# A change to a kernel

A Trainium2 kernel in raw Bass for eight cores. Each change is traced through the code before it is run; then its result is given, and at the end why.

## The inputs

The reference program's inputs, by name, type and shape, before any split over the cores:

~~~text
x: float32 [16, 128, 256]
ctx_512: float32 [16, 128, 64]
L0_xattn_Wc: float32 [256, 256]
L0_xattn_bc: float32 [256]
L0_ffn_gate_w: float32 [8, 256]
L0_ffn_w1: float32 [8, 256, 176]
L0_ffn_w3: float32 [8, 256, 176]
L0_ffn_w2: float32 [8, 176, 256]
L0_ffn_sw1: float32 [256, 352]
L0_ffn_sw3: float32 [256, 352]
L0_ffn_sw2: float32 [352, 256]
L1_ffn_router_w: float32 [256, 32]
L1_ffn_router_bias: float32 [32]
L1_ffn_w_gate: float32 [32, 256, 128]
L1_ffn_w_up: float32 [32, 256, 128]
L1_ffn_w_down: float32 [32, 128, 256]
L1_ffn_sw_gate: float32 [256, 256]
L1_ffn_sw_up: float32 [256, 256]
L1_ffn_sw_down: float32 [256, 256]
L2_xattn_Wq: float32 [256, 256]
L2_xattn_Wkv_expand: float32 [512, 64]
L2_xattn_Wout: float32 [256, 256]
L2_ffn_w_gate_up: float32 [2048, 256]
L2_ffn_w_proj: float32 [256, 1024]
L3_ffn_gate_w: float32 [8, 256]
L3_ffn_gate_bias: float32 [8]
L3_ffn_shared_gw: float32 [704, 256]
L3_ffn_shared_dw: float32 [256, 352]
L3_ffn_up_w: float32 [8, 352, 256]
L3_ffn_down_w: float32 [8, 256, 176]
~~~

## The kernel

This version passes the check below. Parts that the changes do not touch are left out, as marked.

~~~python
from collections import namedtuple
from contextlib import ExitStack
import numpy as np
import concourse.bass as bass
from concourse import mybir
from concourse.alu_op_type import AluOpType as ALU
F32 = mybir.dt.float32
F32R = mybir.dt.float32r
BF16 = mybir.dt.bfloat16
ACT = mybir.ActivationFunctionType
AX = mybir.AxisListType.X
CORES = 8
P = 128
NT = 2
T = NT * P
D = 256
KD = D // P
CD = 64
UNITS = 2 * NT
# ... lines 20 to 23 left out
ROUTED_SCALE = 2.5
BANK = 512
class Attention:
    def __init__(self, name, index, d, ng, own_kv, src, to_x, stats, keys, step):
        self.name, self.index, self.d, self.ng, self.slot = name, index, d, ng, P // ng
        self.own_kv = own_kv
        self.src, self.to_x = src, to_x
        self.stats = stats
        self.keys = keys
        self.rows = 3 * d
# ... lines 34 to 36 left out
        self.unit, self.step = UNITS * index, step
ATT = {
# ... lines 39 to 43 left out
def order(ng):
    res = [("T", 0, 0), ("K", 3, 0), ("F", 0, 0), ("F", 0, 1), ("T", 1, 0), ("K", 1, 0)]
# ... lines 46 to 60 left out
def with_others(stages, others, start, every=1):
    res = []
# ... lines 63 to 66 left out
def with_quant(stages, chunks, start):
# ... lines 68 to 70 left out
    at = [start + round(j * (len(stages) - 1 - start) / n) for j in range(n)]
    res = []
# ... lines 73 to 79 left out
N_GU = KD * 2 * 8 * P
# ... lines 81 to 92 left out
EI = 176
SHARED = 2 * EI
HIDDEN = SHARED + 8 * EI
NB8 = -(-HIDDEN // P)
HPAD = NB8 * P
NB32 = 34
NBQ = 8
W_UP, W_DOWN, W_C = KD * P, 2 * KD * P, 2 * KD * P + D
class Experts:
    def __init__(self, blocks, step, w, stats, route):
        self.n, self.step, self.w, self.stats, self.route = blocks, step, w, stats, route
F0 = Experts(NB8, 0, 0, 1, 0)
F1 = Experts(NB32, NB8, NB8, 3, 1)
F2 = Experts(NBQ, NB8 + NB32, None, 5, None)
F3 = Experts(NB8, NB8 + NB32 + NBQ, NB8 + NB32, 7, 2)
FFN = {"F0": F0, "F1": F1, "F2": F2, "F3": F3}
NW = 2 * NB8 + NB32
IDLE_START, IDLE_KEYS, IDLE_ATT = 9, 3, 18
IDLE_TURN = {"F0": 13, "F1": 6, "wq": 13, "F2": 13, "F3": 6}
# ... lines 112 to 118 stand in the diff
LW_C = sum(LIN_N[k] * LIN_K[k] for k in LIN_N)
TURNS = ["wc", "F0", "F1", "wq", "wout", "F2", "F3"]
TURN_LN = {"F0": 1, "F1": 3, "wq": 4, "F2": 5, "F3": 7}
PRODUCTS = ["wc", "F0", "F1", "wq", "wout", "F3"]
ROUTER = {"F0": "gate0", "F1": "router1", "F3": "gate3"}
FIRST_TILE_EARLY = ("F1", "F3")
KEYS1_AT = 3
KEYS2_AT = 4
KEYS2_UNITS = range(KEYS2_AT + 4, KEYS2_AT + 4 + 3 * UNITS, 3)
SEMAPHORES = (
# ... lines 129 to 138 stand in the diff
QUANT_AT = {F0: (range(KEYS1_AT, KEYS1_AT + 2 * TQ_F0, 2), 0),
            F1: (range(KEYS2_UNITS[-1] + 3, KEYS2_UNITS[-1] + 3 + 4 * TQ_F1, 4), TQ_F0 + TQ_A1)}
QUANT_STEPS = (("Qa", 0), ("Qg", 2), ("Qs", 2), ("Qw", 3), ("Qk", 3), ("Qd", 4), ("Qo", 5))
def ge(eng, semaphore, value):
    if value > 0:
        eng.wait_ge(semaphore, value)
def build(nc, x, ctx, lw, bias_c, bias_r, bias_g, wb, qw, out):
    stack = ExitStack()
    with stack:
        def sb(name, shape, dt=F32, where=stack):
            return where.enter_context(nc.sbuf_tensor(name, shape, dt))
        X = sb("X", [P, NT, D])
# ... lines 151 to 153 left out
        XT = sb("XT", [P, 2, KD, T], F32R)
# ... lines 155 to 158 left out
        IDENT = sb("IDENT", [P, P])
# ... lines 160 to 167 left out
        BG = sb("BG", [P, 8])
        ST6 = sb("ST6", [P, NT, 6])
        MV = sb("MV", [P, NT, 2])
        VE = sb("VE", [P, NT])
# ... lines 172 to 178 stand in the diff
        RI = sb("RI", [P, NT])
        RD = sb("RD", [P, 2, 16])
        ON = sb("ON", [P, 2, P])
        QX = sb("QX", [P, UNITS, BANK], F32R)
        KS1 = {"A1": sb("KS1_A1", [P, UNITS, 4 * P], F32R)}
        VU = {"A1": sb("VU_A1", [P, UNITS, 4, 36])}
        WQ = sb("WQ", [P, N_GU + NBQ * D], F32R)
# ... lines 186 to 190 left out
            KS1["A0"] = sb("KS1_A0", [P, UNITS, 2 * P], F32R, first_keys)
            VU["A0"] = sb("VU_A0", [P, UNITS, 2, 34], F32, first_keys)
        KS2 = sb("KS2", [P, UNITS, 4, 2, P], F32R)
        VU["A2"] = sb("VU_A2", [P, UNITS, 8, 34])
        with ExitStack() as att_stack:
            QXT1 = sb("QXT1", [P, 2, BANK], F32R, att_stack)
            QXT2 = sb("QXT2", [P, 2, BANK], F32R, att_stack)
# ... lines 198 to 212 stand in the diff
        def step_of(idx):
            return idx if idx < F3.w else idx + NBQ
        def turn_at(name):
            return NT * TURNS.index(name)
        def turn_bank(name, t):
            return B[(6 if name in FFN else 0) + t]
        def xn_at(name):
            return NT * list(TURN_LN).index(name)
        def mm_at(name):
            return sum(1 if p in FFN else NT for p in PRODUCTS[:PRODUCTS.index(name)])
# ... lines 223 to 229 stand in the diff
            return S.wlo, idx + 1 - sum(1 for i in LOW_BY_DVE if i < idx)
        def tokens(t):
            return bass.ts(t, P)
        def slots(view, a):
# ... lines 234 to 239 left out
        def quant_stages(f, i):
            if f not in QUANT_AT:
                return []
            steps, first = QUANT_AT[f]
# ... lines 244 to 248 left out
        def _(sp):
            sp.dma_start(X[:, 0], x[0]).then_inc(S.ld_x0, 16)
            sp.dma_start(CTX[:], ctx.rearrange("b p d -> p b d")).then_inc(S.ld_c, 16)
            sp.dma_start(X[:, 1], x[1]).then_inc(S.ld_x1, 16)
            def weights(idx):
                if idx >= RAW:
                    sp.wait_ge(*low_done(idx - RAW))
                sp.dma_start(WS[:, idx % RAW], wb[idx]).then_inc(WSEM[idx % RAW], 16)
            def quant_load(c):
                ge(sp, S.q_w, c - 1)
                sp.dma_start(QA[:, c % 2], qw[:, bass.ts(c, TQ_C)]).then_inc((S.ld_q0, S.ld_q1)[c % 2], 16)
            for idx in range(RAW):
                weights(idx)
            sp.dma_start(LWRAW[:], lw).then_inc(S.ld_lw, 16)
            for dst, src in ((BC, bias_c), (BR, bias_r), (BG, bias_g)):
                n = src.shape[0]
                sp.dma_start(dst[:], src.rearrange("(a n) -> a n", a=1).to_broadcast([P, n])).then_inc(S.ld_b, 16)
            for idx in range(RAW, NW):
                weights(idx)
                if idx == FIRST_SPLIT - 1:
                    sp.wait_ge(S.lwl, 1)
                    quant_load(0)
                    quant_load(1)
                for c in range(2, N_TQ):
# ... lines 273 to 277 left out
                    elif before < BEFORE_A2:
                        after = F1.w + QUANT_AT[F1][0][before - TQ_F0 - TQ_A1] + 3 + AHEAD + RAW
                    else:
                        after = F1.w + F1.n - 1 + AHEAD + RAW
# ... lines 282 to 288 stand in the diff
        @block.gpsimd
        def _(pool):
            made = [0]
            def const(ins):
                ins.then_inc(S.const, 1)
                made[0] += 1
                pool.wait_ge(S.const, made[0])
            def identity():
                const(nc.gpsimd.memset(IDENT[:], 0.0))
                nc.gpsimd.affine_select(out=IDENT[:], in_=IDENT[:], compare_op=ALU.not_equal, fill=1.0, base=0,
                                        pattern=[[-1, P]], channel_multiplier=1).then_inc(S.ident, 1)
                const(nc.gpsimd.memset(HALF[:], -0.5))
            def causal_masks():
                for n, (held, of_query, of_key) in enumerate(((KK, 1, -1), (AO, -1, 1))):
# ... lines 303 to 305 left out
                    nc.gpsimd.affine_select(out=view, in_=view, compare_op=ALU.is_ge, fill=NEG, base=0,
                                            pattern=[[0, 4], [of_key, P]], channel_multiplier=of_query).then_inc(S.mask, 1)
# ... lines 308 to 322 left out
            def own_values_zero():
                a = ATT["A2"]
                pool.wait_ge(S.o, UNITS)
# ... lines 326 to 331 left out
            def own_keys(n):
                a, b, u, k = ATT["A2"], n // 2, n % 2, n % 2
                src, dst = heads(KK[:, b, bass.ts(u, P)], a), slots(KU[:, k], a)
                if n == 0:
                    pool.wait_ge(S.kt, 2)
                    pool.wait_ge(S.kv_mm, NT)
                    nc.gpsimd.memset(KU[:].bitcast(F32), -1.0).then_inc(S.pad, 1)
                    pool.wait_ge(S.pad, 4)
                pool.wait_ge(S.kv_out, b + 1)
                ge(pool, S.ku_t, n - 1)
                nc.gpsimd.tensor_copy(dst[:, :, :, 0:a.d], src)
                nc.gpsimd.tensor_copy(dst[:, :, :, a.d:2 * a.d], src).then_inc(S.ku_hi, 1)
                pool.wait_ge(S.ku_hi, n + 1)
                nc.gpsimd.tensor_tensor(dst[:, :, :, 2 * a.d:3 * a.d], src, dst[:, :, :, 0:a.d].bitcast(F32),
                                        ALU.subtract).then_inc(S.ku, 1)
            def query_pads(a):
                ge(pool, S.rq, a.unit)
                for n in range(UNITS):
                    last = nc.gpsimd.memset(slots(QX[:, n], a)[:, :, :, a.rows:].bitcast(F32), 0.0)
                last.then_inc(S.qpad, 1)
            def split_low(idx):
# ... lines 353 to 362 stand in the diff
                    pool.wait_ge(S.q_k, c + 1)
                    pool.wait_ge(S.q_w, c + 1)
                    nc.gpsimd.tensor_tensor(QS[:, k], QK[:, k], QW[:, k], ALU.subtract).then_inc(S.q_d, 1)
                    pool.wait_ge(S.q_d, c + 1)
                    nc.gpsimd.tensor_tensor(QK[:, k], QW[:, k], QS[:, k], ALU.add).then_inc(S.q_r, 1)
            def group_ones():
                nc.gpsimd.memset(GROUP[:], 0.0).then_inc(S.group, 1)
                for g in range(P // TQ_G):
# ... lines 371 to 380 stand in the diff
                            own_keys(KEYS2_UNITS.index(i))
            identity()
            query_pads(ATT["A0"])
            zero_keys("A0")
# ... lines 385 to 391 left out
            nc.gpsimd.tensor_tensor(LW[:, 1], LWRAW[:], LW[:, 0].bitcast(F32), ALU.subtract).then_inc(S.lwl, 1)
            pool.wait_ge(S.ld_b, 3 * 16)
            pool.wait_ge(S.qh, UNITS)
            for t in range(NT):
                nc.gpsimd.tensor_tensor(X[:, t], X[:, t], BC[:], ALU.add).then_inc(S.wcb, 1)
# ... lines 397 to 409 stand in the diff
                quant(stage, c)
                if (stage, c) == ("O", 1):
                    root(3, 0)
            root(3, 1)
            experts(F1)
            query_pads(ATT["A2"])
            for t in range(NT):
                root(4, t)
            for stage, c, _ in ORDER["A2"]:
# ... lines 419 to 424 stand in the diff
            query_pads(ATT["A3"])
            for t in range(NT):
# ... lines 427 to 433 stand in the diff
            def split_high(idx):
                act.wait_ge(WSEM[idx % RAW], 16 * (idx // RAW + 1))
                if idx >= RING:
                    act.wait_ge(S.dn, step_of(idx - RING) + 1)
                nc.scalar.copy(WH[:, idx % RING], WS[:, idx % RAW]).then_inc(S.whi, 1)
# ... lines 439 to 447 left out
            def first_silu():
                act.wait_ge(S.ones, 1)
                nc.scalar.activation(ONE_SILU[:], ONES[:], ACT.Silu)
            def high(name):
                for t in range(NT):
                    act.wait_ge(S.ln_t, turn_at(name) + t + 1)
                    nc.scalar.copy(XT[:, 0, :, tokens(t)], turn_bank(name, t)[:, 0:D].rearrange("p (c q) -> p c q", c=KD)).then_inc(S.ln_hi, 1)
            def query_high(a, xbase, n):
                b, u = n // 2, n % 2
                if n == 0:
                    act.wait_ge(S.qpad, a.index + 1)
# ... lines 459 to 461 left out
                else:
                    act.wait_ge(S.ln_out, out_at("wq") + b + 1)
                    src = AO[:, b, bass.ts(u, P)]
                nc.scalar.copy(slots(QX[:, n], a)[:, :, :, 2 * a.d:3 * a.d], heads(src, a)).then_inc(S.qhi, 1)
# ... lines 466 to 479 left out
            def attention(a, xbase=None):
# ... lines 481 to 483 left out
                for stage, n, s in ORDER[a.name]:
# ... lines 485 to 509 left out
                    if stage == "L":
                        act.wait_ge(S.ld_lw, 16)
                        nc.scalar.copy(LW[:, 0], LWRAW[:]).then_inc(S.lwh, 1)
                    if stage == "M":
                        act.wait_ge(S.mask, 2)
                        nc.scalar.copy((MQ, MK)[n][:], (KK, AO)[n][:].rearrange("p t d -> p (t d)")).then_inc(S.mask, 1)
            def exponentials(f):
                if f is F0:
                    act.wait_ge(S.re, 1)
                    nc.scalar.activation(R8[1][:], R8[0][:], ACT.Exp).then_inc(S.ep, 1)
                else:
                    act.wait_ge(S.ln_out, out_at("F1" if f is F1 else "F3") + 1)
                    n = 32 if f is F1 else 8
                    nc.scalar.activation((RT if f is F1 else R8)[0][:], LG[:, :, 0:n], ACT.Exp).then_inc(S.ep, 1)
            def own_keys(at):
                if at == 0:
                    act.wait_ge(S.kv_t, 1)
                    nc.scalar.copy(XTC[:, 0], B[6][0:CD, 0:T]).then_inc(S.kv_hi, 1)
                if at == 3:
                    a = ATT["A2"]
                    act.wait_ge(S.vu, 3)
                    for t in range(NT):
                        act.wait_ge(S.kv_mm, t + 1)
                        of_v = B[6 + t][:, D:].rearrange("p (u g j d) -> p u g j d", u=2, g=a.ng, j=4)
                        for u in range(2):
                            for g in range(a.ng):
                                c = g * (a.d + 1)
                                nc.scalar.copy(VU["A2"][:, 2 * t + u, 4 * g:4 * g + 4, c:c + a.d], of_v[:, u, g])
                        nc.scalar.copy(KK[:, t], B[6 + t][:, 0:D]).then_inc(S.kv_out, 1)
                if at + KEYS2_AT - 4 in KEYS2_UNITS:
                    n = KEYS2_UNITS.index(at + KEYS2_AT - 4)
                    act.wait_ge(S.ku_t, n + 1)
                    act.wait_ge(S.pad, 3)
                    a = ATT["A2"]
                    for g in range(a.ng):
                        row = slice(g * a.slot, (g + 1) * a.slot)
                        last = nc.scalar.copy(KS2[row, n, :, g], B[6 + n % 2][row].rearrange("p (j k) -> p j k", j=4))
                    last.then_inc(S.k2own, 1)
            def experts(f):
                def silu(i):
                    n = f.step + i
                    act.wait_ge(S.gate, n + 1)
                    ge(act, S.mul, n - 2)
# ... lines 553 to 573 stand in the diff
                    for stage, c in quant_stages(f, i):
# ... lines 575 to 582 stand in the diff
            high("wc")
# ... lines 584 to 594 stand in the diff
            high("F2")
            experts(F2)
            attention(ATT["A3"], 2 * UNITS)
            high("F3")
# ... lines 599 to 601 left out
        def _(dve):
            linked = [0]
            def link(ins):
                ins.then_inc(S.chain, 1)
                linked[0] += 1
                dve.wait_ge(S.chain, linked[0])
            def stats(k, t):
                n = NT * k + t
                nc.vector.bn_stats(ST6[:, t], X[:, t]).then_inc(S.bn, 1)
                dve.wait_ge(S.bn, n + 1)
                nc.vector.bn_aggr(MV[:, t], ST6[:, t]).then_inc(S.ag, 1)
                dve.wait_ge(S.ag, n + 1)
                nc.vector.tensor_scalar(VE[:, t:t + 1], MV[:, t, 1:2], LN_EPS, None, ALU.add).then_inc(S.ve, 1)
            def normalise(k, t, cols, signal):
                dve.wait_ge(S.rs, NT * k + t + 1)
                nc.vector.tensor_scalar(XN[:, t, cols], X[:, t, cols], MV[:, t, 0:1], RS[:, t:t + 1],
                                        ALU.subtract, ALU.mult).then_inc(signal, 1)
            def keys(name):
# ... lines 620 to 627 left out
                nc.vector.tensor_tensor(kx[:, :, 2 * a.d:3 * a.d], of_ctx, kx[:, :, 0:a.d].bitcast(F32),
                                        ALU.subtract).then_inc(S.kx, 1)
            def turn(name):
# ... lines 631 to 633 left out
                for t in range(NT):
# ... lines 635 to 637 left out
                    hi = XT[:, 0, :, tokens(t)]
                    nc.vector.tensor_tensor(XT[:, 1, :, tokens(t)], turn_bank(name, t)[:, 0:D].rearrange("p (c q) -> p c q", c=KD),
                                            hi.bitcast(F32), ALU.subtract).then_inc(S.ln_lo, 1)
            def product(name, stats_of=None):
                for t in range(NT):
                    dve.wait_ge(S.ln_mm, mm_at(name) + t + 1)
                    got = B[2 + t][:, 0:D]
# ... lines 645 to 652 left out
            def logits(f):
# ... lines 654 to 657 left out
                got = B[5][:, 0:NT * n].rearrange("p (t n) -> p t n", t=NT)
                nc.vector.tensor_scalar(LG[:, :, 0:n], got, 1.0 if f is F0 else -1.0, None, ALU.mult).then_inc(S.ln_out, 1)
                if f is F0:
                    dve.wait_ge(S.ln_out, out_at(name) + 1)
# ... lines 662 to 680 left out
            def route_of_8(f, part):
                r0, r1, r5 = R8[0][:], R8[1][:], R8[5][:]
                soft = f is F0
                if part == 0:
                    logits(f)
                    if soft:
                        of_all = LG[:, :, 0:8]
                        link(nc.vector.tensor_reduce(R1[:], of_all, AX, ALU.max))
                        nc.vector.tensor_tensor(r0, of_all, R1[:].unsqueeze(2).to_broadcast([P, NT, 8]),
                                                ALU.subtract).then_inc(S.re, 1)
                if part == 1:
                    dve.wait_ge(S.ep, f.route + 1)
                    if soft:
                        total = share(r1, 8)
                        link(nc.vector.tensor_tensor(r0, r1, total, ALU.mult))
                    else:
                        inverse_of_one_more(r0)
                        link(nc.vector.tensor_tensor(r1, r0, BG[:].unsqueeze(1).to_broadcast([P, NT, 8]), ALU.add))
                    largest(r0 if soft else r1, 2)
                if part == 2:
# ... lines 701 to 718 stand in the diff
                four = biased.rearrange("p t (g i) -> p t g i", i=4)
                if part == 0:
                    logits(f)
                if part == 1:
                    dve.wait_ge(S.ep, f.route + 1)
# ... lines 724 to 741 left out
                if part == 4:
                    link(nc.vector.tensor_scalar(masked, masked, 0.0, None, ALU.add))
                    largest(masked, 8)
                    mark(masked, biased, masked)
                if part == 5:
# ... lines 747 to 753 stand in the diff
                if a.src == "x":
                    normalise(a.stats, b, cols, S.axn)
                    src = heads(XN[:, b, cols], a)
                    nc.vector.tensor_scalar(qx[:, :, :, 0:a.d], heads(X[:, b, cols], a), MV[:, b, 0:1], RS[:, b:b + 1],
                                            ALU.subtract, ALU.mult).then_inc(S.qh, 1)
                else:
                    src = heads(AO[:, b, cols], a)
                    dve.wait_ge(S.ln_out, out_at("wq") + b + 1)
                    nc.vector.tensor_copy(qx[:, :, :, 0:a.d], src).then_inc(S.qh, 1)
                dve.wait_ge(S.qh, a.unit + n + 1)
                nc.vector.tensor_tensor(qx[:, :, :, a.d:2 * a.d], src, qx[:, :, :, 0:a.d].bitcast(F32),
                                        ALU.subtract).then_inc(S.qlo, 1)
            def quant(stage, c, bank):
                k = c % 2
                if stage == "Qs":
                    dve.wait_ge(S.q_sum, c + 1)
                    ge(dve, S.q_r, c - 1)
                    nc.vector.tensor_scalar(QS[:, k], bank[:], 1.0 / TQ_G, 1e-8, ALU.mult, ALU.max).then_inc(S.q_s, 1)
                if stage == "Qk":
# ... lines 773 to 778 left out
                    nc.vector.tensor_tensor(QK[:, k], QK[:, k], QG[:, k], ALU.mult).then_inc(S.q_k, 1)
                if stage == "Qd":
                    dve.wait_ge(S.q_k, c + 1)
                    dve.wait_ge(S.q_w, c + 1)
                    nc.vector.tensor_tensor(QS[:, k], QK[:, k], QW[:, k], ALU.subtract).then_inc(S.q_d, 1)
                    dve.wait_ge(S.q_d, c + 1)
                    nc.vector.tensor_tensor(QK[:, k], QW[:, k], QS[:, k], ALU.add).then_inc(S.q_r, 1)
            def attention(a, to_stats=None):
                dve.wait_ge(S.qpad, a.index + 1)
# ... lines 788 to 790 left out
                for stage, n, s in ORDER[a.name]:
# ... lines 792 to 801 left out
                    if stage == "O":
                        b, cols = n // 2, bass.ts(n % 2, P)
                        if a.to_x and n == 2:
                            dve.wait_ge(S.qhi, a.unit + 2)
# ... lines 806 to 808 left out
                        got = bank[:, 0:4 * a.m].rearrange("p (j g c) -> p j g c", j=4, g=a.ng)
                        rd = RD[:, n % 2, 0:4 * a.ng].rearrange("p (j g) -> p j g", j=4)
                        nc.vector.reciprocal(rd, got[:, :, :, a.d]).then_inc(S.rd, 1)
                        dve.wait_ge(S.rd, u0 + 1)
                        dst = ON[:, n % 2] if a.to_x else AO[:, b, cols]
                        done = nc.vector.tensor_tensor(heads(dst, a), got[:, :, :, 0:a.d],
                                                       rd.unsqueeze(3).to_broadcast([P, 4, a.ng, a.d]), ALU.mult)
                        if a.to_x:
                            done.then_inc(S.on, 1)
                            dve.wait_ge(S.on, on + n + 1)
                            done = nc.vector.tensor_tensor(X[:, b, cols], X[:, b, cols], ON[:, n % 2], ALU.add)
                        done.then_inc(S.o, 1)
# ... lines 821 to 825 left out
                    if stage == "W":
                        dve.wait_ge(S.whi, n + 1)
                        nc.vector.tensor_tensor(WL[:, n % RING], WS[:, n % RAW], WH[:, n % RING].bitcast(F32),
                                                ALU.subtract).then_inc(S.wlo_dve, 1)
            def own_keys():
# ... lines 831 to 898 stand in the diff
                    for t in range(NT):
# ... lines 900 to 912 stand in the diff
                        stats(to_stats, t)
            nc.vector.memset(XT[:, 0].bitcast(F32), 1.0)
            nc.vector.memset(ONES[:], 1.0).then_inc(S.ones, 1)
            for t in range(NT):
# ... lines 917 to 933 left out
            turn("F2")
            experts(F2, 6)
            attention(ATT["A3"], 7)
            turn("F3")
# ... lines 938 to 947 stand in the diff
            def keys(name, bank):
                j = key_index(name)
                pe.wait_ge(S.kx, j + 1)
                for n in range(UNITS):
                    last = nc.tensor.transpose(bank[:, tokens(n)], KX[:, tokens(n)].bitcast(F32), IDENT[:])
                last.then_inc(S.kt, 1)
            def turn(name):
                for t in range(NT):
# ... lines 956 to 960 left out
                    else:
                        a = ATT["A0" if name == "wc" else "A2"]
                        pe.wait_ge(S.o, a.unit + 2 * t + 2)
# ... lines 964 to 969 left out
            def router(name):
                n, at = LIN_N[ROUTER[name]], LIN_AT[ROUTER[name]]
                for t in range(NT):
                    res = B[5][:, bass.ts(t, n)]
                    for part in range(2):
                        pe.wait_ge((S.ln_hi, S.ln_lo)[part], turn_at(name) + t + 1)
# ... lines 976 to 982 left out
            def product(name):
                pe.wait_ge(S.lwl, 1)
                n = LIN_N[name]
                for t in range(NT):
                    pe.wait_ge(S.ln_lo, turn_at(name) + t + 1)
                    res = B[2 + t][:, 0:n]
# ... lines 989 to 997 left out
            def attention(a):
                def turned(stage, n):
# ... lines 1000 to 1044 left out
                for stage, n, s in ORDER[a.name]:
# ... lines 1046 to 1054 left out
                    elif stage == "S":
                        pe.wait_ge(S.q2, a.unit + n + 1)
# ... lines 1057 to 1065 left out
                    elif stage == "O":
                        bank = turned("O", n)
                        pe.wait_ge(S.ot, a.unit + n + 1)
# ... lines 1069 to 1071 left out
            def own_keys(at):
                if at == 0:
                    for t in range(NT):
                        last = nc.tensor.transpose(B[6][0:CD, tokens(t)], CTX[:, t], IDENT[:])
                    last.then_inc(S.kv_t, 1)
                if at == 2:
                    pe.wait_ge(S.kv_lo, 1)
                    w = bass.ds(LIN_AT["wkv"], LIN_N["wkv"])
                    for t in range(NT):
                        three(B[6 + t][:], XTC[:, 0, tokens(t)], XTC[:, 1, tokens(t)], LW[0:CD, 0, w],
                              LW[0:CD, 1, w]).then_inc(S.kv_mm, 1)
                if at + KEYS2_AT - 3 in KEYS2_UNITS:
                    n = KEYS2_UNITS.index(at + KEYS2_AT - 3)
                    pe.wait_ge(S.ku, n + 1)
                    pe.wait_ge(S.kv_out, NT)
                    ge(pe, S.k2own, n - 1)
                    for j in range(4):
                        last = nc.tensor.transpose(B[6 + n % 2][:, tokens(j)], KU[:, n % 2, tokens(j)].bitcast(F32), IDENT[:])
                    last.then_inc(S.ku_t, 1)
            def experts(name):
                f = FFN[name]
                def gate_up(i):
                    n = f.step + i
                    if f is F2:
                        pe.wait_ge(S.q_out, N_TQ)
# ... lines 1097 to 1106 stand in the diff
                            for c in range(KD):
                                x, first, final = XT[:, part, c], part == 0 and c == 0, part == 1 and c == KD - 1
                                if f is F2:
                                    w = WQ[:, bass.ts((2 * c + side) * NBQ + i, P)]
                                    last = nc.tensor.matmul(bank[:, 0:T], w, x, start=first, stop=final)
                                    continue
                                at = bass.ds(side * W_UP + c * P, P)
                                last = nc.tensor.matmul(bank[:, 0:T], WH[:, k, at], x, start=first, stop=final)
# ... lines 1115 to 1133 stand in the diff
                            res, w = B[6 + t][:, 0:D], WQ[:, bass.ds(N_GU + i * D, D)]
                            nc.tensor.matmul(res, hi, w, start=i == 0, stop=False)
                            last = nc.tensor.matmul(res, lo, w, start=False, stop=i == f.n - 1)
# ... lines 1137 to 1146 stand in the diff
                    for t in range(NT):
                        last = nc.tensor.matmul(B[4 + t][:, 0:2], SQ[:, i % 2, tokens(t)], ONES[:], start=i == 0, stop=i == f.n - 1)
                    last.then_inc(S.ss, 1)
                if f is F2:
                    keep_clock(2, B[1], IDENTR[:], KS1["A1"][:, 0])
# ... lines 1152 to 1163 stand in the diff
                        if stage == "Qs":
                            if f is F0:
                                pe.wait_ge(S.k2, 2)
                            else:
                                pe.wait_ge(S.k2own, UNITS)
# ... lines 1169 to 1172 left out
            pe.wait_ge(S.ones, 1)
# ... lines 1174 to 1201 left out
def _blocks(gate, up, down):
    n = -(-gate.shape[1] // P)
    res = np.zeros((n, P, W_C), np.float32)
# ... lines 1205 to 1208 left out
    for at, w in ((0, gate), (W_UP, up)):
# ... lines 1210 to 1215 left out
def layout(i):
# ... lines 1217 to 1227 left out
    w0 = _blocks(cat([i["L0_ffn_sw1"], _wide(i["L0_ffn_w1"])], 1), cat([i["L0_ffn_sw3"], _wide(i["L0_ffn_w3"])], 1),
                 cat([i["L0_ffn_sw2"], i["L0_ffn_w2"].reshape(-1, D)]))
    w1 = _blocks(cat([i["L1_ffn_sw_gate"], _wide(i["L1_ffn_w_gate"])], 1), cat([i["L1_ffn_sw_up"], _wide(i["L1_ffn_w_up"])], 1),
                 cat([i["L1_ffn_sw_down"], i["L1_ffn_w_down"].reshape(-1, D)]))
    e3, s3 = i["L3_ffn_up_w"].transpose(0, 2, 1), i["L3_ffn_shared_gw"].T
    w3 = _blocks(cat([s3[:, SHARED:], _wide(e3[:, :, 0:EI])], 1), cat([s3[:, 0:SHARED], _wide(e3[:, :, EI:])], 1),
# ... lines 1234 to 1250 left out
~~~

## The check

Each version is built for the chip and then run in the instruction-level simulator with its race detector on. The run must end, and the outputs must be finite and agree with the reference within bounds. A version can fail by a data race, a semaphore race, a deadlock, NaN or inf, wrong values, a read of memory that it has not written, or a refusal by the build. The simulator fills memory that was never written with NaN and refuses most reads of bytes that still belong to an earlier tile. The race detector takes semaphore waits and drains, with what follows from them, as order. Queue order serves between TensorE's matmuls and transposes, except in the row-tile case below; on another engine it does not order a compute instruction's write after an earlier compute instruction's read, whatever the distance. It also counts as data races, when nothing orders them, two engines on one PSUM bank and 32-partition quadrant, reads included; two matmuls from different row tiles of one tiling mode into one bank and quadrant; and two Pool instructions in which different Q7 cores both read or both write the same 16 partitions, the cores being counted from each operand's start partition. A wait on an engine's compute instruction covers its earlier compute instructions. Most reads of SBUF or PSUM bytes last written under another tensor's name are refused, padding included.

## Change 1, to the kernel above

~~~diff
--- before.py
+++ after.py
@@ -112,7 +112,10 @@
 RAW, RING = 4, 8
 LAG = 3
 AHEAD = RING - LAG - 1
+HALF_E = 32
+TURN_AT = 3
 FIRST_SPLIT = 6
+EARLY = 4
 LIN_N = {"gate0": 8, "wc": 256, "router1": 32, "wq": 256, "wkv": 512, "wout": 256, "gate3": 8}
 LIN_K = {k: 1 if k == "wkv" else KD for k in LIN_N}
 LIN_AT = {k: sum(LIN_N[j] * LIN_K[j] for j in list(LIN_N)[:i]) for i, k in enumerate(LIN_N)}
@@ -129,10 +132,10 @@
     "ld_x0 ld_x1 ld_c ld_b ld_lw st_out0 st_out1 const ident mask pad lwh lwl chain "
     "bn ag ve rs ep "
     "ln_xn ln_t ln_hi ln_lo ln_mm ln_out wcb "
-    "re wgt wgx wgx_shared "
+    "re wgt wts wtt wtk sel sw "
     "kx kt k2 vu kv_t kv_hi kv_lo kv_mm kv_out ku_hi ku ku_t k2own "
     "axn qh qhi qlo tq q1 f mx rq q2 st ex pv ot tb rd on o qpad "
-    "w0 w1 w2 w3 whi wlo wlo_dve gate gu sil mul av wb ah al dn y ones sq ss ms rms acc "
+    "w0 w1 w2 w3 whi wlo wlo_dve gate gu sil mul wb ah al dn ones sq ss ms rms acc "
     "ld_q0 ld_q1 group q_w q_g q_a q_sum q_s q_k q_d q_r q_out"
 ).split()
 Semaphores = namedtuple("Semaphores", SEMAPHORES)
@@ -172,7 +175,10 @@
         RS = sb("RS", [P, NT])
         HALF = sb("HALF", [P, NT])
         LG = sb("LG", [P, NT, 32])
-        WGT = sb("WGT", [P, NT, 32])
+        WTS = sb("WTS", [P, NT, 2 * HALF_E], F32R)
+        WT = sb("WT", [2 * HALF_E, T], F32R)
+        SEL8 = sb("SEL8", [2 * HALF_E, HPAD], F32R)
+        SEL32 = sb("SEL32", [2 * HALF_E, HALF_E], F32R)
         RT = [sb(f"RT{i}", [P, NT, 32]) for i in range(3)]
         R8 = [sb(f"R8_{i}", [P, NT, 8]) for i in range(6)]
         R1 = sb("R1", [P, NT])
@@ -198,15 +204,14 @@
             EX = sb("EX", [P, 4, BANK], F32, att_stack)
             OT = sb("OT", [P, 2, BANK], F32, att_stack)
         SIL = sb("SIL", [P, 3, T])
-        AV = sb("AV", [P, 3, T])
         AH = sb("AH", [P, 3, T], F32R)
         AL = sb("AL", [P, 3, T], F32R)
-        WGX = sb("WGX", [P, NT, HPAD])
+        SQ = sb("SQ", [P, 2, T])
+        sb("UNUSED", [P, 10 * BANK - 11 * T])
         with ExitStack() as lw_stack:
             LWRAW = sb("LWRAW", [P, LW_C], F32, lw_stack)
         QA = sb("QA", [P, 2, TQ_C])
         QW, QG, QU, QS, QK = (sb(f"Q{n}", [P, 2, TQ_C], BF16) for n in "WGUSK")
-        SQ = sb("SQ", [P, 2, T])
         B = [stack.enter_context(nc.psum_tensor(f"B{i}", [P, BANK], F32)) for i in range(8)]
         S = Semaphores(*(stack.enter_context(nc.semaphore(n)) for n in SEMAPHORES))
         WSEM = (S.w0, S.w1, S.w2, S.w3)
@@ -223,7 +228,13 @@
         def out_at(name):
             return mm_at(name)
         def routed_at(f, i):
-            return max(0, i - 2) + (NB8 - 2 if f is F3 else 0)
+            return max(0, i - 2) + {F0: 0, F1: NB8 - 2, F2: 0, F3: NB8 + NB32 - 4}[f]
+        def routed(f):
+            return f in (F0, F1, F3)
+        def down_bank(f, t):
+            return B[5][:, bass.ts(t, D)] if f is F1 else B[6 + t][:, 0:D]
+        def hidden(n):
+            return B[2 + n % 2][:, T:2 * T]
         def low_done(idx):
             if idx in LOW_BY_DVE:
                 return S.wlo_dve, LOW_BY_DVE.index(idx) + 1
@@ -282,7 +293,7 @@
                     if idx == after:
                         quant_load(c)
             for t in range(NT):
-                sp.wait_ge(S.acc, 2 * NT + t + 1)
+                sp.wait_ge(S.acc, 3 * NT + t + 1)
                 sp.dma_start(out[t], X[:, t]).then_inc((S.st_out0, S.st_out1)[t], 16)
             sp.wait_ge(S.st_out0, 16)
             sp.wait_ge(S.st_out1, 16)
@@ -353,10 +364,22 @@
                 pool.wait_ge(S.whi, idx + 1)
                 nc.gpsimd.tensor_tensor(WL[:, idx % RING], WS[:, idx % RAW], WH[:, idx % RING].bitcast(F32),
                                         ALU.subtract).then_inc(S.wlo, 1)
-            def weight_columns_shared(attention):
-                pool.wait_ge(S.o, attention.unit + UNITS)
-                nc.gpsimd.memset(WGX[:, :, 2 * P:SHARED], 1.0)
-                nc.gpsimd.memset(WGX[:, :, HIDDEN:], 1.0).then_inc(S.wgx_shared, 1)
+            def whose_hidden():
+                for half in range(2):
+                    rows = slice(half * HALF_E, (half + 1) * HALF_E)
+                    const(nc.gpsimd.memset(SEL8[rows].bitcast(F32), 1.0))
+                    const(nc.gpsimd.affine_select(out=SEL8[rows], in_=SEL8[rows].bitcast(F32), compare_op=ALU.is_ge, fill=0.0, base=0,
+                                                  pattern=[[1, HPAD]], channel_multiplier=-EI))
+                    nc.gpsimd.affine_select(out=SEL8[rows], in_=SEL8[rows].bitcast(F32), compare_op=ALU.is_ge, fill=0.0, base=EI - 1,
+                                            pattern=[[-1, HPAD]], channel_multiplier=EI).then_inc(S.sel, 1)
+                    const(nc.gpsimd.memset(SEL32[rows].bitcast(F32), 0.0))
+                    nc.gpsimd.affine_select(out=SEL32[rows], in_=SEL32[rows].bitcast(F32), compare_op=ALU.not_equal, fill=1.0, base=0,
+                                            pattern=[[-1, HALF_E]], channel_multiplier=1).then_inc(S.sel, 1)
+                    pool.wait_ge(S.sel, 2 * half + 2)
+            def shared_weights(turned):
+                ge(pool, S.wtt, turned)
+                const(nc.gpsimd.memset(WTS[:].bitcast(F32), 0.0))
+                nc.gpsimd.memset(WTS[:, :, 0:2].bitcast(F32), 1.0).then_inc(S.wts, 1)
             def quant(stage, c):
                 if stage == "Qk":
                     k = c % 2
@@ -371,10 +394,13 @@
                     pool.wait_ge(S.group, g + 1)
                     nc.gpsimd.memset(GROUP[bass.ts(g, TQ_G), bass.ts(g, TQ_G)], 1.0).then_inc(S.group, 1)
                 pool.wait_ge(S.group, 1 + P // TQ_G)
+            def early(f):
+                for i in range(EARLY):
+                    split_low(f.w + AHEAD + i)
             def experts(f):
                 for i in range(f.n):
                     ahead = f.w + i + AHEAD
-                    if FIRST_SPLIT <= ahead < NW:
+                    if FIRST_SPLIT <= ahead < NW and not (f is not F0 and i < EARLY):
                         split_low(ahead)
                     if f is F1:
                         if i in KEYS2_UNITS:
@@ -397,13 +423,15 @@
             zero_keys("A1")
             values("A1")
             group_ones()
-            weight_columns_shared(ATT["A0"])
+            shared_weights(0)
+            whose_hidden()
             for t in range(NT):
                 root(1, t)
             experts(F0)
             query_pads(ATT["A1"])
             for t in range(NT):
                 root(2, t)
+            early(F1)
             causal_masks()
             own_values_zero()
             for stage, c, _ in ORDER["A1"]:
@@ -419,6 +447,8 @@
                 quant(stage, c)
             for t in range(NT):
                 root(5, t)
+            early(F3)
+            shared_weights(2)
             for t in range(NT):
                 pool.wait_ge(S.ms, t + 1)
                 nc.gpsimd.tensor_tensor(RI[:, t:t + 1], R1[:, t:t + 1], HALF[:, t:t + 1], ALU.pow).then_inc(S.rms, 1)
@@ -427,7 +457,6 @@
                 root(6, t)
             for t in range(NT):
                 root(7, t)
-            weight_columns_shared(ATT["A3"])
             experts(F3)
         @block.scalar
         def _(act):
@@ -553,21 +582,22 @@
                     nc.scalar.activation(SIL[:, n % 3], B[n % 2][:, 0:T], ACT.Silu).then_inc(S.sil, 1)
                 def hidden_high(i):
                     n = f.step + i
-                    if f in (F0, F3) and i >= 2:
-                        act.wait_ge(S.av, routed_at(f, i) + 1)
-                    else:
-                        act.wait_ge(S.mul, n + 1)
+                    act.wait_ge(S.mul, n + 1)
                     if f is F2:
                         ge(act, S.ss, i - 1)
-                        nc.scalar.activation(SQ[:, i % 2], AV[:, n % 3], ACT.Square).then_inc(S.sq, 1)
+                        nc.scalar.activation(SQ[:, i % 2], hidden(n), ACT.Square).then_inc(S.sq, 1)
                     ge(act, S.dn, n - 2)
-                    nc.scalar.copy(AH[:, n % 3], AV[:, n % 3]).then_inc(S.ah, 1)
-                parted = 2 if f in (F0, F3) else 1
+                    nc.scalar.copy(AH[:, n % 3], hidden(n)).then_inc(S.ah, 1)
+                def token_weights():
+                    act.wait_ge(S.wtt, f.route + 1)
+                    nc.scalar.copy(WT[:], B[4][0:2 * HALF_E, 0:T]).then_inc(S.wtk, 1)
                 for i in range(f.n):
                     silu(i)
-                    if i >= parted:
-                        hidden_high(i - parted)
-                    if f is not F2 and FIRST_SPLIT <= f.w + i + AHEAD < NW:
+                    if routed(f) and i == TURN_AT:
+                        token_weights()
+                    if i >= 1:
+                        hidden_high(i - 1)
+                    if routed(f) and FIRST_SPLIT <= f.w + i + AHEAD < NW and not (f is not F0 and i < EARLY):
                         split_high(f.w + i + AHEAD)
                     if f is F0 and i == KEYS1_AT:
                         keys("A1", B[5])
@@ -575,8 +605,10 @@
                         quant(stage, c)
                     if f is F1:
                         own_keys(i - KEYS2_AT)
-                for i in range(f.n - parted, f.n):
-                    hidden_high(i)
+                hidden_high(f.n - 1)
+            def early(f):
+                for i in range(EARLY):
+                    split_high(f.w + AHEAD + i)
             act.wait_ge(S.ident, 1)
             nc.scalar.copy(IDENTR[:], IDENT[:]).then_inc(S.ident, 1)
             attention(ATT["A0"], 0)
@@ -584,11 +616,13 @@
             high("F0")
             exponentials(F0)
             experts(F0)
+            early(F1)
             attention(ATT["A1"], UNITS)
             high("F1")
             exponentials(F1)
             experts(F1)
             high("wq")
+            early(F3)
             attention(ATT["A2"])
             first_silu()
             high("wout")
@@ -701,18 +735,13 @@
                     mark(r5, r5, r0 if soft else r1)
                     link(nc.vector.tensor_tensor(r1, r1 if soft else r0, r5, ALU.mult))
                     total = share(r1, 8)
-                    nc.vector.tensor_tensor(WGT[:, :, 0:8], r1, total, ALU.mult).then_inc(S.wgt, 1)
-                if 2 <= part < 6:
-                    weight_columns(f, part - 2)
-            def weight_columns(f, pair):
-                if pair == 0:
-                    dve.wait_ge(S.wgt, f.route + 1)
-                    dve.wait_ge(S.wgx_shared, 1 if f is F0 else 2)
-                cols = bass.ds(SHARED + 2 * pair * EI, 2 * EI)
-                for t in range(NT):
-                    last = nc.vector.tensor_copy(WGX[:, t, cols].rearrange("p (e i) -> p e i", i=EI),
-                                                 WGT[:, t, 2 * pair:2 * pair + 2].unsqueeze(2).to_broadcast([P, 2, EI]))
-                last.then_inc(S.wgx, 1)
+                    link(nc.vector.tensor_tensor(r1, r1, total, ALU.mult))
+                    dve.wait_ge(S.wts, 1 if soft else 2)
+                    weights_in_two(r1, 2, 8)
+            def weights_in_two(v, at, n):
+                high, low = WTS[:, :, at:at + n], WTS[:, :, HALF_E + at:HALF_E + at + n]
+                link(nc.vector.tensor_copy(high, v))
+                nc.vector.tensor_tensor(low, v, high.bitcast(F32), ALU.subtract).then_inc(S.wgt, 1)
             def route_of_32(f, part):
                 r0, r1, r2, r3, r4, r5 = (r[:] for r in R8)
                 chances, biased, masked = (r[:] for r in RT)
@@ -747,7 +776,9 @@
                     link(nc.vector.tensor_tensor(chances, chances, masked, ALU.mult))
                     total = share(chances, 32)
                     link(nc.vector.tensor_tensor(chances, chances, total, ALU.mult))
-                    nc.vector.tensor_scalar(WGT[:], chances, ROUTED_SCALE, None, ALU.mult).then_inc(S.wgt, 1)
+                    link(nc.vector.tensor_scalar(chances, chances, ROUTED_SCALE, None, ALU.mult))
+                    dve.wait_ge(S.wtt, 1)
+                    weights_in_two(chances, 0, 32)
             def queries(a, n):
                 b, cols = n // 2, bass.ts(n % 2, P)
                 qx = slots(QX[:, n], a)
@@ -831,68 +862,54 @@
                 dve.wait_ge(S.kv_hi, 1)
                 nc.vector.tensor_tensor(XTC[:, 1], B[6][0:CD, 0:T], XTC[:, 0].bitcast(F32), ALU.subtract).then_inc(S.kv_lo, 1)
             def experts(f, to_stats=None):
+                def weigh(i):
+                    n = f.step + i
+                    dve.wait_ge(S.sil, n + 1)
+                    dve.wait_ge(S.wb, routed_at(f, i) + 1)
+                    nc.vector.tensor_tensor(SIL[:, n % 3], B[4][:, 0:T], SIL[:, n % 3], ALU.mult).then_inc(S.sw, 1)
                 def mul(i):
                     n = f.step + i
+                    if routed(f) and i >= 2:
+                        weigh(i)
+                        dve.wait_ge(S.sw, routed_at(f, i) + 1)
+                    else:
+                        dve.wait_ge(S.sil, n + 1)
                     dve.wait_ge(S.gu, n + 1)
-                    dve.wait_ge(S.sil, n + 1)
-                    ge(dve, S.al, n - 2)
-                    nc.vector.tensor_tensor(AV[:, n % 3], B[2 + n % 2][:, 0:T], SIL[:, n % 3], ALU.mult).then_inc(S.mul, 1)
-                def weigh(i):
-                    n = f.step + i
-                    dve.wait_ge(S.mul, n + 1)
-                    dve.wait_ge(S.wb, routed_at(f, i) + 1)
-                    nc.vector.tensor_tensor(AV[:, n % 3], B[4][:, 0:T], AV[:, n % 3], ALU.mult).then_inc(S.av, 1)
+                    ge(dve, S.al, n - 1)
+                    nc.vector.tensor_tensor(hidden(n), B[2 + n % 2][:, 0:T], SIL[:, n % 3], ALU.mult).then_inc(S.mul, 1)
                 def low(i):
                     n = f.step + i
                     dve.wait_ge(S.ah, n + 1)
                     ge(dve, S.dn, n - 2)
-                    nc.vector.tensor_tensor(AL[:, n % 3], AV[:, n % 3], AH[:, n % 3].bitcast(F32), ALU.subtract).then_inc(S.al, 1)
-                def add(i):
-                    n = f.step + i
-                    dve.wait_ge(S.dn, n + 1)
-                    ge(dve, S.y, i)
-                    for t in range(NT):
-                        got = B[4 + n % 2][:, bass.ts(t, D)]
-                        if i < 2:
-                            last = nc.vector.tensor_tensor(X[:, t], got, X[:, t], ALU.add)
-                        else:
-                            last = nc.vector.scalar_tensor_tensor(out=X[:, t], in0=got, scalar=WGT[:, t, i - 2:i - 1],
-                                                                  in1=X[:, t], op0=ALU.mult, op1=ALU.add)
-                    last.then_inc(S.y, 1)
+                    nc.vector.tensor_tensor(AL[:, n % 3], hidden(n), AH[:, n % 3].bitcast(F32), ALU.subtract).then_inc(S.al, 1)
                 def route(part):
                     if f is F1:
                         route_of_32(f, part)
                     elif f is not F2:
                         route_of_8(f, part)
-                parted = 2 if f in (F0, F3) else 1
                 route(0)
                 for i in range(f.n):
                     mul(i)
-                    if i >= parted:
-                        low(i - parted)
-                    route(i + 1)
-                    if f in (F0, F3) and i >= 3:
-                        weigh(i - 1)
-                    if f is F1:
-                        if i >= LAG:
-                            add(i - LAG)
-                        if i == KEYS2_AT:
-                            own_keys()
+                    if i == 0:
+                        route(1)
+                        if f is F1:
+                            route(2)
+                    else:
+                        low(i - 1)
+                    if i == 1:
+                        if f is F1:
+                            route(3)
+                            route(4)
+                            route(5)
+                        else:
+                            route(2)
+                    if f is F1 and i == KEYS2_AT:
+                        own_keys()
                     if f is F0 and i == KEYS1_AT - 1:
                         keys("A1")
                     for stage, c in quant_stages(f, i):
                         quant(stage, c, B[5 if f is F0 else 6])
-                if f in (F0, F3):
-                    weigh(f.n - 1)
-                for i in range(f.n - parted, f.n):
-                    low(i)
-                if f is F1:
-                    for i in range(f.n - LAG, f.n):
-                        add(i)
-                    dve.wait_ge(S.y, f.n)
-                    for t in range(NT):
-                        stats(to_stats, t)
-                    return
+                low(f.n - 1)
                 dve.wait_ge(S.dn, f.step + f.n)
                 if f is F2:
                     dve.wait_ge(S.ss, f.n)
@@ -900,13 +917,13 @@
                         nc.vector.tensor_scalar(R1[:, t:t + 1], B[4 + t][:, 0:1], 1.0 / (f.n * P), RMS_EPS,
                                                 ALU.mult, ALU.add).then_inc(S.ms, 1)
                 for t in range(NT):
-                    at = NT * (F0, F2, F3).index(f) + t
+                    at = NT * (F0, F1, F2, F3).index(f) + t
                     if f is F2:
                         dve.wait_ge(S.rms, t + 1)
                         done = nc.vector.scalar_tensor_tensor(out=X[:, t], in0=B[6 + t][:, 0:D], scalar=RI[:, t:t + 1],
                                                               in1=X[:, t], op0=ALU.mult, op1=ALU.add)
                     else:
-                        done = nc.vector.tensor_tensor(X[:, t], B[6 + t][:, 0:D], X[:, t], ALU.add)
+                        done = nc.vector.tensor_tensor(X[:, t], down_bank(f, t), X[:, t], ALU.add)
                     done.then_inc(S.acc, 1)
                     if to_stats:
                         dve.wait_ge(S.acc, at + 1)
@@ -938,10 +955,10 @@
             experts(F3)
         @block.tensor
         def _(pe):
-            def three(res, l_hi, l_lo, r_hi, r_lo, first=True, last=True):
-                nc.tensor.matmul(res, l_hi, r_hi, start=first, stop=False)
-                nc.tensor.matmul(res, l_hi, r_lo, start=False, stop=False)
-                return nc.tensor.matmul(res, l_lo, r_hi, start=False, stop=last)
+            def three(res, l_hi, l_lo, r_hi, r_lo, first=True, last=True, halves=False):
+                nc.tensor.matmul(res, l_hi, r_hi, start=first, stop=False, skip_group_check=halves)
+                nc.tensor.matmul(res, l_hi, r_lo, start=False, stop=False, skip_group_check=halves)
+                return nc.tensor.matmul(res, l_lo, r_hi, start=False, stop=last, skip_group_check=halves)
             def keep_clock(n, bank, by, of):
                 for _ in range(n):
                     nc.tensor.matmul(bank[:, 0:of.shape[1]], by, of, start=True, stop=True)
@@ -1097,10 +1114,14 @@
                     else:
                         pe.wait_ge(*low_done(f.w + i))
                         k = (f.w + i) % RING
-                    ge(pe, S.mul, n - 1)
+                    ge(pe, S.sil, n - 1)
                     if i == 0 and f is not F2:
                         router(name)
                     for bank, side, signal in ((B[n % 2], 0, S.gate), (B[2 + n % 2], 1, S.gu)):
+                        if side == 1 and routed(f) and i > TURN_AT:
+                            weights_to_hidden(i if i > TURN_AT + 1 else TURN_AT)
+                        if side == 1:
+                            ge(pe, S.al, n - 1)
                         for part in range(2):
                             if i == 0 and side == 0:
                                 pe.wait_ge((S.ln_hi, S.ln_lo)[part], turn_at(name) + NT)
@@ -1115,19 +1136,23 @@
                                 if part == 0:
                                     nc.tensor.matmul(bank[:, 0:T], WL[:, k, at], x, start=False, stop=False)
                         last.then_inc(signal, 1)
+                def weights_turned():
+                    pe.wait_ge(S.wgt, f.route + 1)
+                    for t in range(NT):
+                        last = nc.tensor.transpose(B[4][0:2 * HALF_E, tokens(t)], WTS[:, t].bitcast(F32), IDENT[:])
+                    last.then_inc(S.wtt, 1)
                 def weights_to_hidden(i):
-                    n = f.step + i
-                    pairs = min(4, -(-((i + 1) * P - SHARED) // (2 * EI)))
-                    pe.wait_ge(S.wgx, (0 if f is F0 else 4) + pairs)
-                    ge(pe, S.av, routed_at(f, i))
-                    for t in range(NT):
-                        last = nc.tensor.transpose(B[4][:, tokens(t)], WGX[:, t, bass.ts(i, P)], IDENT[:])
-                    last.then_inc(S.wb, 1)
+                    if i == 2:
+                        pe.wait_ge(S.wtk, f.route + 1)
+                        pe.wait_ge(S.sel, 4)
+                    ge(pe, S.sw, routed_at(f, i))
+                    whose = SEL32[:, i - 2:i - 1].to_broadcast([2 * HALF_E, P]) if f is F1 else SEL8[:, bass.ts(i, P)]
+                    nc.tensor.matmul(B[4][:, 0:T], whose, WT[:], start=True, stop=True).then_inc(S.wb, 1)
                 def down(i):
                     n = f.step + i
                     pe.wait_ge(S.al, n + 1)
-                    if f is F1:
-                        ge(pe, S.y, i - 1)
+                    if f is F1 and i == 0:
+                        pe.wait_ge(S.ln_out, out_at("F1") + 1)
                     for t in range(NT):
                         hi, lo = AH[:, n % 3, tokens(t)], AL[:, n % 3, tokens(t)]
                         if f is F2:
@@ -1137,10 +1162,7 @@
                             continue
                         k = (f.w + i) % RING
                         w_hi, w_lo = WH[:, k, W_DOWN:], WL[:, k, W_DOWN:]
-                        if f is F1:
-                            last = three(B[4 + n % 2][:, bass.ts(t, D)], hi, lo, w_hi, w_lo)
-                        else:
-                            last = three(B[6 + t][:, 0:D], hi, lo, w_hi, w_lo, i == 0, i == f.n - 1)
+                        last = three(down_bank(f, t), hi, lo, w_hi, w_lo, i == 0 and (f is not F1 or t == 0), i == f.n - 1, f is F1)
                     last.then_inc(S.dn, 1)
                 def squares(i):
                     pe.wait_ge(S.sq, i + 1)
@@ -1152,12 +1174,16 @@
                 for i in range(f.n + LAG):
                     if i < f.n:
                         gate_up(i)
-                    if f in (F0, F3) and 2 <= i - 1 < f.n:
-                        weights_to_hidden(i - 1)
-                    if i >= LAG:
-                        if f is F2:
-                            squares(i - LAG)
+                    if routed(f) and i == TURN_AT + 1:
+                        weights_to_hidden(i)
+                    if f is F2 and i >= LAG:
+                        squares(i - LAG)
+                    if i >= LAG and not (routed(f) and i == TURN_AT + 1):
                         down(i - LAG)
+                    if routed(f) and i == TURN_AT:
+                        down(i + 1 - LAG)
+                        weights_turned()
+                        weights_to_hidden(2)
                     if f is F0 and i == KEYS1_AT:
                         keys("A1", B[5])
                     for stage, c in quant_stages(f, i):
~~~

### Trace

1. The diff, hunk by hunk.
 - Constants: HALF_E=32, TURN_AT=3, EARLY=4.
 - Semaphores: av, y, wgx, wgx_shared go; wts, wtt, wtk, sel, sw come.
 - SBUF: WGT, AV, WGX go; WTS, WT, SEL8, SEL32, UNUSED come; SQ moves.
 - Helpers: routed_at rebased; routed, down_bank, and hidden(n) = columns T:2T of B[2+n%2].
 - SP: output waits on acc 3*NT+t+1.
 - Pool: whose_hidden, shared_weights and early replace weight_columns_shared.
 - ACT: hidden_high reads PSUM; token_weights copies B[4] to WT; early splits.
 - DVE: weights_in_two; weigh now multiplies SIL and runs inside mul; add is removed; the loop is reordered.
 - PE: skip_group_check; gate_up waits on sil and al; weights_turned; weights_to_hidden is a matmul; F1's down accumulates in B[5]; the loop is reordered.

2. Space. T=256, HPAD=14*128=1792. The attention region freed before SIL holds QXT1, QXT2, EX, OT: 2+2+4+2 = 10 BANK = 5120 floats. SIL, AH, AL take 9T and SQ 2T, so 11T, and UNUSED fills 10*BANK-11T. The new tail equals the freed region. Outside it, SEL8 1792 + SEL32 32 + WTS 128 + WT 256 = 2208 come. The old tail ran 6656-5120 = 1536 past the region, and WGT's 64 and SQ's 512 go too. Net growth is about 96 floats per partition where SQ counted towards the peak. The whole total cannot be formed from the printed lines.

3. Operand rules for the new accesses. `mul` writes hidden(n) with one PSUM input, B[2+n%2][:, 0:T], and SIL from SBUF. `low` has one PSUM input. `weigh` has one, B[4]. The Trainium skill's PSUM page allows a VectorE instruction at most one PSUM tensor input and asks for 4-byte writes; F32 meets both. All Pool operands are SBUF.

4. Could the up matmul's start flag destroy hidden? The Trainium skill's PSUM page says the flag clears bits over the bank and not data, and nothing accumulates into T:2T. For ordering, up(n) waits on `ge(pe, S.al, n - 1)`, which covers low(n-2), itself behind ah(n-2). ACT's reads and DVE's accesses to that bank are therefore finished. This closes on that line for conflicts; what the line costs is followed in steps 7 and 8.

5. Pool constants. Each in-place affine_select follows a memset under `const`, which waits. Between the two selects on a SEL8 half there is also `const`. WTS is memset whole, waited, then columns 0:2 are set to 1.0 with S.wts. DVE waits `S.wts, 1` before weights_in_two for F0. The wait `pe.wait_ge(S.sel, 4)` matches two increments per half.

6. F0 on ACT, step=0. i=0: silu(0). i=1: silu(1), hidden_high(0). i=2: silu(2) waits gate 3 and `ge(act, S.mul, n - 2)` at 0; hidden_high(1) waits mul 2. i=3: silu(3) waits gate 4 and mul 1, then token_weights waits wtt 1. Nothing on ACT up to here waits directly on something ACT itself would do later.

7. F0 on DVE, by hand. i=0: mul(0) waits sil 1 and gu 1; then route(1). i=1: mul(1) waits sil 2 and gu 2; `low(i - 1)` is low(0), giving al=1; then route(2), giving wgt=1. i=2: mul(2) comes first. The condition `routed(f) and i >= 2` holds, so weigh(2) runs: `dve.wait_ge(S.wb, routed_at(f, i) + 1)` with routed_at(F0,2)=max(0,0)+0=0, hence wb >= 1. Only after mul(2) does the loop reach low(1), the increment that takes al to 2.

8. F0 on PE, by hand. gate_up(0): al wait -1, skipped. gate_up(1): 0, skipped. gate_up(2): `ge(pe, S.al, 1)`, met by low(0). gate_up(2) also waits sil 1, met by ACT. At loop i=3, gate_up(3) runs first. Its gate half waits sil 2 and issues, giving gate=4. Its up half: `i > TURN_AT` is 3 > 3, false, so no weights_to_hidden there. Then `ge(pe, S.al, n - 1)` waits for al >= 2.

9. Can al reach 2? S.al is incremented only in `low`. low(1) sits behind mul(2) on DVE's single stream, and mul(2) waits wb >= 1. S.wb is incremented only in weights_to_hidden. Its first call is `weights_to_hidden(2)` in the block `if routed(f) and i == TURN_AT`, which comes after gate_up(3), down(0), down(1) and weights_turned in the same loop trip. PE stands in gate_up(3) before any of them.
 So PE waits for al 2, DVE waits for wb 1, and each increment lies behind the other's wait.

10. Is there another path? A second hold exists even without the gate_up line: `down(i + 1 - LAG)` is down(1), whose `pe.wait_ge(S.al, n + 1)` is again al >= 2, still before weights_to_hidden(2). An earlier wb from another phase could release DVE, but F0 is the first routed phase and routed_at starts at 0 there. ACT cannot help: ah 2 can be reached, since hidden_high(1) needs only mul 2, but al is DVE's. The DVE loop and the PE loop are printed in full through these lines; the left-out quant lines come after the blocked points and do not touch al or wb in what is shown.

11. Remaining places, briefly. F1's group in B[5] starts only at i=0, t=0; t=1's first matmul finds cleared bits and overwrites, in the same bank, with disjoint columns. B[5]'s router result is guarded by the `ln_out` wait in down(0). acc counts: F3 has index 3 of (F0, F1, F2, F3), so 3*NT matches SP. WT's overwrite for F1 comes after F0's matmuls through sw and later phases. None of these is reached.

12. Weighing. The cycle in F0 at i=2 on DVE against i=3 on PE is fixed by program order and holds on every schedule. Nothing printed before it gives a data race or an unwritten read, and the new operands show no plain rule breach; a refusal by the build over space or over the broadcast stationary operand remains a small chance. The forecast is a deadlock in F0: PE held on S.al >= 2, DVE on S.wb >= 1, and ACT soon after on S.wtt >= 1.

Verdict before the run: it deadlocks (chance of passing: 3 in 100).

### Result

The version deadlocked.

~~~text
DeadlockException: Deadlock detected!
simulate(): machine quiescent with 56 timeline(s) still parked — deadlock:
  core 0 I-1782: parked on SemWait { wait: SyncWait { sync_type: semaphore, id: 176, ant_name: Some("wb"), wait_mode: sem_ge_imm, wait_value: Some(1), wait_reg: None }, receive_overhead_ns: 7 }
  core 0 I-297: parked on SemWait { wait: SyncWait { sync_type: semaphore, id: 169, ant_name: Some("whi"), wait_mode: sem_ge_imm, wait_value: Some(8), wait_reg: None }, receive_overhead_ns: 35 }
[cut]
~~~

## Trying a fix

Steps 7 to 9 found it. `wb` at 1 is DVE's wait in `weigh(2)`; `whi` at 8 is Pool's in `split_low(7)`, whose ACT copy stands behind `token_weights`. `low(1)` must precede `mul(2)`, which frees both PE holds on `al` 2, including the one in step 10.

~~~diff
--- before.py
+++ after.py
@@ -890,4 +890,6 @@
                 route(0)
                 for i in range(f.n):
+                    if i >= 1:
+                        low(i - 1)
                     mul(i)
                     if i == 0:
@@ -895,6 +897,4 @@
                         if f is F1:
                             route(2)
-                    else:
-                        low(i - 1)
                     if i == 1:
                         if f is F1:
~~~

`low(1)` needs only `ah` 2, from `hidden_high(1)` behind gate 3 and `mul` 2, so `al` reaches 2 and PE comes to `weights_to_hidden(2)`. Recounting i = 3, 4, 5 and F2's `ss` waits finds no new cycle; F1 and F3 share the loop. The banks and buffers keep their waits. The risk lies in what the deadlock hid: the broadcast of `SEL32`, the two groups in B[5], and left-out quant lines. Chance of passing: 83 in 100.

The patched version passed the check.

The run confirms that the cycle is gone and that the forecast's hidden faults do not show in simulation; the patched version was not run on a chip. The patch cures the deadlock but adds more order than needed. Only i = 2 requires the swap, yet in all four phases `mul(i)` now stands behind `low(i - 1)` and its wait on `ah`, which gives up a possible overlap with ACT's `hidden_high(i - 1)`. No other printed place needs mending.

## Why change 1 failed

The deciding rule comes from the code: one engine's waits run in program order, so an increment must not stand behind a wait that needs that increment first. Before the change, `gate_up` waited on `mul` and not on `al`, `weights_to_hidden` preceded `down`, and DVE ran `low(1)` before `weigh(2)`. A chip would hang too (not run); the Trainium skill's page on debugging hangs lists unsatisfiable semaphore waits as a cause.

The trace in hindsight. Step 9 decided it, with the counts of steps 7 and 8. Recounted: `routed_at(F0, 2)` is 0, `gate_up(3)` asks for `al` 2, net SBUF growth is 2208 - 2112 = 96 floats, and `acc` starts F3 at 3*NT.

Step 10's second hold is true and mattered for the repair: relaxing `gate_up`'s wait alone would have left `down(1)` waiting.

The result settles step 12's small doubt of a build refusal, since simulation began, and the passing run bears out step 11 in simulation. Step 2 rightly left the SBUF total open, because it rests on left-out lines. Step 12's stop on `wtt` is not in the printed message, but Pool's park fits it.

To carry over. When a change adds or moves a wait or an increment, write the trips of the engines concerned side by side, the first ones included, and check that no awaited increment stands behind a wait that needs, directly or through other engines, something the waiting engine does only later.
